# Hand-over from the shared-expert phase to the routed-expert phase: last row stores, first row gathers, and the semaphore between them

A Trainium2 kernel in raw Bass, reviewed for correctness before it was run.

## The reference

~~~python
import numpy as np
import jax
import jax.numpy as jnp
def _softmax(x, axis=-1):
    return jax.nn.softmax(x, axis=axis)
def _gelu(x):
    return jax.nn.gelu(x, approximate=True)
def _silu(x):
    return jax.nn.silu(x)
def _sigmoid(x):
    return jax.nn.sigmoid(x)
def _layernorm(x, axis=-1, eps=1e-05):
    m = jnp.mean(x, axis=axis, keepdims=True)
    v = jnp.var(x, axis=axis, keepdims=True)
    return (x - m) / jnp.sqrt(v + eps)
def _scatter_add(tgt, idx, src, axis=0):
    return tgt.at[idx].add(src)
def _segment_sum(src, seg, n):
    return jax.ops.segment_sum(src, seg, n)
kernel_name = 'mk_seq_preln_d1_jaxref_r4_bbcf32'
def setup_inputs(seed: int=0):
    np.random.seed(seed)
    _w = jnp.asarray
    def _L0_attn_setup():
        import jax, jax.numpy as jnp
        import numpy as np
        B, S, D_IN = (2, 512, 512)
        D_OUT, DL, H = (512, 128, 16)
        DH = D_OUT // H
        key = jax.random.key(seed)
        ks = jax.random.split(key, 20)
        g = lambda k, shp: jax.random.normal(k, shp, dtype=jnp.float32) * 0.02
        return {'x': jax.random.normal(ks[0], (B, S, D_IN), dtype=jnp.float32), 'wq_w': g(ks[1], (D_IN, D_OUT)), 'wq_b': g(ks[2], (D_OUT,)), 'wk_w': g(ks[3], (D_IN, D_OUT)), 'wk_b': g(ks[4], (D_OUT,)), 'wkl_w': g(ks[5], (D_OUT, DL)), 'wkl_b': g(ks[6], (DL,)), 'wv_w': g(ks[7], (D_IN, D_OUT)), 'wv_b': g(ks[8], (D_OUT,)), 'wvl_w': g(ks[9], (D_OUT, DL)), 'wvl_b': g(ks[10], (DL,)), 'upk_w': g(ks[11], (H, DL, DH)), 'upk_b': g(ks[12], (H, DH)), 'upv_w': g(ks[13], (H, DL, DH)), 'upv_b': g(ks[14], (H, DH)), 'wo_w': g(ks[15], (D_OUT, D_OUT)), 'wo_b': g(ks[16], (D_OUT,))}
    _L0_attn_in = _L0_attn_setup()
    def _L0_ffn_setup():
        import jax, jax.numpy as jnp
        import numpy as np
        NUM_EXPERTS = 8
        TOP_K = 2
        ROUTED_SCALE = 1.0
        D_MODEL = 512
        D_FFN = 352
        key = jax.random.key(seed)
        ks = jax.random.split(key, 8)
        s = 0.02
        return {'hidden_states': jax.random.normal(ks[0], (2, 256, D_MODEL), jnp.float32), 'gate_w': jax.random.normal(ks[1], (NUM_EXPERTS, D_MODEL), jnp.float32) * s, 'w_gate': jax.random.normal(ks[2], (NUM_EXPERTS, D_MODEL, D_FFN), jnp.float32) * s, 'w_up': jax.random.normal(ks[3], (NUM_EXPERTS, D_MODEL, D_FFN), jnp.float32) * s, 'w_down': jax.random.normal(ks[4], (NUM_EXPERTS, D_FFN, D_MODEL), jnp.float32) * s, 'sw_gate': jax.random.normal(ks[5], (D_MODEL, D_FFN), jnp.float32) * s, 'sw_up': jax.random.normal(ks[6], (D_MODEL, D_FFN), jnp.float32) * s, 'sw_down': jax.random.normal(ks[7], (D_FFN, D_MODEL), jnp.float32) * s}
    _L0_ffn_in = _L0_ffn_setup()
    _d = {'L0_attn_x': _L0_attn_in['x'], 'L0_attn_wq_w': _L0_attn_in['wq_w'], 'L0_attn_wq_b': _L0_attn_in['wq_b'], 'L0_attn_wk_w': _L0_attn_in['wk_w'], 'L0_attn_wk_b': _L0_attn_in['wk_b'], 'L0_attn_wkl_w': _L0_attn_in['wkl_w'], 'L0_attn_wkl_b': _L0_attn_in['wkl_b'], 'L0_attn_wv_w': _L0_attn_in['wv_w'], 'L0_attn_wv_b': _L0_attn_in['wv_b'], 'L0_attn_wvl_w': _L0_attn_in['wvl_w'], 'L0_attn_wvl_b': _L0_attn_in['wvl_b'], 'L0_attn_upk_w': _L0_attn_in['upk_w'], 'L0_attn_upk_b': _L0_attn_in['upk_b'], 'L0_attn_upv_w': _L0_attn_in['upv_w'], 'L0_attn_upv_b': _L0_attn_in['upv_b'], 'L0_attn_wo_w': _L0_attn_in['wo_w'], 'L0_attn_wo_b': _L0_attn_in['wo_b'], 'L0_ffn_gate_w': _L0_ffn_in['gate_w'], 'L0_ffn_w_gate': _L0_ffn_in['w_gate'], 'L0_ffn_w_up': _L0_ffn_in['w_up'], 'L0_ffn_w_down': _L0_ffn_in['w_down'], 'L0_ffn_sw_gate': _L0_ffn_in['sw_gate'], 'L0_ffn_sw_up': _L0_ffn_in['sw_up'], 'L0_ffn_sw_down': _L0_ffn_in['sw_down']}
    _x0 = _d['L0_attn_x']
    _d['L0_attn_x'] = jax.random.normal(jax.random.fold_in(jax.random.key(seed), 1), (2, 2048, 512), dtype=_x0.dtype)
    del _x0
    return _d
def reference(L0_attn_x, L0_attn_wq_w, L0_attn_wq_b, L0_attn_wk_w, L0_attn_wk_b, L0_attn_wkl_w, L0_attn_wkl_b, L0_attn_wv_w, L0_attn_wv_b, L0_attn_wvl_w, L0_attn_wvl_b, L0_attn_upk_w, L0_attn_upk_b, L0_attn_upv_w, L0_attn_upv_b, L0_attn_wo_w, L0_attn_wo_b, L0_ffn_gate_w, L0_ffn_w_gate, L0_ffn_w_up, L0_ffn_w_down, L0_ffn_sw_gate, L0_ffn_sw_up, L0_ffn_sw_down):
    def _L0_attn_ref(x, wq_w, wq_b, wk_w, wk_b, wkl_w, wkl_b, wv_w, wv_b, wvl_w, wvl_b, upk_w, upk_b, upv_w, upv_b, wo_w, wo_b):
        import jax, jax.numpy as jnp
        import numpy as np
        B, S, D_IN = (2, 512, 512)
        D_OUT, DL, H = (512, 128, 16)
        DH = D_OUT // H
        b, s, _ = x.shape
        k_lat = (x @ wk_w + wk_b) @ wkl_w + wkl_b
        v_lat = (x @ wv_w + wv_b) @ wvl_w + wvl_b
        q = (x @ wq_w + wq_b).reshape(b, s, H, DH).transpose(0, 2, 1, 3)
        k = jnp.einsum('bsl,hld->bhsd', k_lat, upk_w) + upk_b[None, :, None, :]
        v = jnp.einsum('bsl,hld->bhsd', v_lat, upv_w) + upv_b[None, :, None, :]
        scores = jnp.einsum('bhqd,bhkd->bhqk', q, k) / jnp.sqrt(jnp.float32(DH))
        causal = jnp.tril(jnp.ones((s, s), dtype=bool))
        scores = jnp.where(causal[None, None], scores, -jnp.inf)
        attn = jax.nn.softmax(scores, axis=-1)
        out = jnp.einsum('bhqk,bhkd->bhqd', attn, v)
        out = out.transpose(0, 2, 1, 3).reshape(b, s, D_OUT)
        return out @ wo_w + wo_b
    def _L0_ffn_ref(hidden_states, gate_w, w_gate, w_up, w_down, sw_gate, sw_up, sw_down):
        import jax, jax.numpy as jnp
        import numpy as np
        NUM_EXPERTS = 8
        TOP_K = 2
        ROUTED_SCALE = 1.0
        D_MODEL = 512
        D_FFN = 352
        B, S, D = hidden_states.shape
        x = hidden_states.reshape(-1, D)
        T = x.shape[0]
        logits = jnp.einsum('td,ed->te', x.astype(jnp.float32), gate_w)
        probs = jax.nn.softmax(logits, axis=-1)
        topk_w, topk_ids = jax.lax.top_k(probs, TOP_K)
        topk_w = topk_w / jnp.sum(topk_w, axis=-1, keepdims=True)
        gates = jnp.zeros((T, NUM_EXPERTS), jnp.float32).at[jnp.arange(T)[:, None], topk_ids].add(topk_w)
        gates = gates.astype(x.dtype)
        g = jnp.einsum('td,edf->etf', x, w_gate)
        u = jnp.einsum('td,edf->etf', x, w_up)
        h = jax.nn.silu(g) * u
        down = jnp.einsum('etf,efd->etd', h, w_down)
        routed = jnp.einsum('te,etd->td', gates, down)
        routed = routed * ROUTED_SCALE
        shared = jax.nn.silu(x @ sw_gate) * (x @ sw_up) @ sw_down
        out = routed + shared
        return out.reshape(B, S, D)
    x = L0_attn_x
    x = x + _L0_attn_ref(_layernorm(x, axis=-1), L0_attn_wq_w, L0_attn_wq_b, L0_attn_wk_w, L0_attn_wk_b, L0_attn_wkl_w, L0_attn_wkl_b, L0_attn_wv_w, L0_attn_wv_b, L0_attn_wvl_w, L0_attn_wvl_b, L0_attn_upk_w, L0_attn_upk_b, L0_attn_upv_w, L0_attn_upv_b, L0_attn_wo_w, L0_attn_wo_b)
    x = x + _L0_ffn_ref(_layernorm(x, axis=-1), L0_ffn_gate_w, L0_ffn_w_gate, L0_ffn_w_up, L0_ffn_w_down, L0_ffn_sw_gate, L0_ffn_sw_up, L0_ffn_sw_down)
    return x
_drawn_inputs = setup_inputs
def setup_inputs(seed=0):
    import zlib
    import numpy as np
    out = dict(_drawn_inputs(seed))
    spreads = {}
    factors = {'L0_attn_wq_w': 8.0,
     'L0_attn_wq_b': 8.0,
     'L0_attn_wk_w': 8.0,
     'L0_attn_wk_b': 200.0,
     'L0_attn_wkl_w': 8.0,
     'L0_attn_wkl_b': 200.0,
     'L0_attn_wv_w': 8.0,
     'L0_attn_wv_b': 8.0,
     'L0_attn_wvl_w': 8.0,
     'L0_attn_wvl_b': 30.317,
     'L0_attn_upk_w': 8.0,
     'L0_attn_upk_b': 200.0,
     'L0_attn_upv_w': 8.0,
     'L0_attn_upv_b': 48.72,
     'L0_attn_wo_w': 5.837,
     'L0_attn_wo_b': 81.669,
     'L0_ffn_gate_w': 8.0,
     'L0_ffn_w_gate': 8.0,
     'L0_ffn_w_up': 8.0,
     'L0_ffn_w_down': 8.0,
     'L0_ffn_sw_gate': 8.0,
     'L0_ffn_sw_up': 8.0,
     'L0_ffn_sw_down': 8.0}
    for name, (base, spread) in spreads.items():
        noise = np.random.default_rng([zlib.crc32(name.encode()), seed]).standard_normal(out[name].shape)
        drawn = base * np.exp(spread * noise) if base else spread * noise
        out[name] = jnp.asarray(drawn.astype(out[name].dtype))
    for name, factor in factors.items():
        out[name] = (out[name] * factor).astype(out[name].dtype)
    return out
~~~

## The kernel before

This version passed the check below.

Parts that the change does not touch are left out, as marked.

~~~python
from contextlib import ExitStack
import concourse.bass as bass
from concourse import mybir
F32 = mybir.dt.float32
F32R = mybir.dt.float32r
BF16 = mybir.dt.bfloat16
I32 = mybir.dt.int32
U32 = mybir.dt.uint32
ALU = mybir.AluOpType
ACT = mybir.ActivationFunctionType
AX = mybir.AxisListType
P = 128
BATCH, SEQ, D = 2, 2048, 512
T = BATCH * SEQ
H, DH, DL = 16, 32, 128
KD = D // P
CH = 512
NCH = T // CH
CPB = SEQ // CH
TPC = CH // P
EPS = 1e-5
EULER = 2.718281828459045
POS, CNT = 64, 128
E = 8
F = 352
FS = [(0, P), (P, P), (2 * P, F - 2 * P)]
NF = len(FS)
NT = T // P
SLOTS = 512
NB = (2 * T + E * (SLOTS - 1)) // SLOTS
TPB = SLOTS // P
PLACES = E * T + NB * SLOTS
RUN = 87
class Alloc:
    def __init__(self, nc, ctx):
        self.nc, self.ctx = nc, ctx
    def sb(self, name, shape, dt=F32):
        return self.ctx.enter_context(self.nc.sbuf_tensor(name, shape, dt))
    def bank(self, name, cols=512, dt=F32):
        return self.ctx.enter_context(self.nc.psum_tensor(name, [P, cols], dt))
    def sem(self, name):
        return self.ctx.enter_context(self.nc.semaphore(name))
# ... lines 43 to 58 left out
def phase_project(nc, x, w, scratch):
    with ExitStack() as ctx:
# ... lines 61 to 71 left out
        xin = al.sb("a_xin", [P, TPC, D])
        xn = al.sb("a_xn", [P, TPC, D])
        xh, xl = al.sb("a_xh", [P, KD, CH], F32R), al.sb("a_xl", [P, KD, CH], F32R)
        st = al.sb("a_stats", [P, TPC, 6])
# ... lines 76 to 93 left out
        s_split = al.sem("a_weights_split")
        s_x = al.sem("a_x_in")
        s_xfree = al.sem("a_x_read")
        s_stat = al.sem("a_stats_made")
# ... lines 98 to 109 left out
        NP = 2 + KD + KD + TPC
        Q0, K0, V0 = 2, 2 + KD, 2 + 2 * KD
        with nc.Block() as block:
# ... lines 113 to 143 left out
            def _(g):
                make_identity(g, ident, s_id, 0)
                g.memset(mhalf[:], -0.5).then_inc(s_vare, 1)
                def chunk(c, first=False):
                    if not first:
                        g.wait_ge(s_xfree, c)
                    g.dma_start(xin[:], x[bass.ds(c * CH, CH), :].rearrange("(t p) n -> p t n", p=P)).then_inc(s_x, 16)
                    wait_apart(g, s_var, c * TPC + TPC, s_gpass)
                    g.tensor_scalar(vare[:], mv[:, :, 1], EPS, None, ALU.add).then_inc(s_vare, 1)
# ... lines 153 to 196 left out
            def _(v):
                def norm(c, first=False):
                    v.wait_ge(s_x, c * 16 + 16)
                    for t in range(TPC):
                        v.bn_stats(st[:, t], xin[:, t]).then_inc(s_stat, 1)
# ... lines 202 to 207 left out
                    for t in range(TPC):
                        ins = v.tensor_scalar(xn[:, t], xin[:, t], mv[:, t, 0:1], rstd[:, t:t + 1], ALU.subtract, ALU.mult)
                        ins.then_inc(s_xn, 1)
                    v.wait_ge(s_xn, c * TPC + TPC)
# ... lines 212 to 248 left out
            def _(pe):
# ... lines 250 to 271 left out
                def transposes(c, first=False):
                    pe.wait_ge(s_xn, c * TPC + TPC)
                    for k in range(KD):
                        if not first:
                            pe.wait_ge(s_xl, (c - 1) * KD + k + 1)
                        for t in range(TPC):
                            ins = pe.transpose(tb[k][:, t * P:(t + 1) * P], xn[:, t, k * P:(k + 1) * P], ident[:])
                        ins.then_inc(s_t, 1)
                def products(c, js, first=False):
# ... lines 281 to 308 left out
GPB = H // 4
NG = BATCH * GPB
HG = 4
PAIRS = 2
NQ = SEQ // CH
SCALE = 1.0 / DH ** 0.5
ORDER = ((0, 1, 2, 3), (0, 1, 4, 2, 5, 3, 6, 7), (0, 1, 2, 8, 3, 4, 9, 5, 6, 10, 7, 11),
         (0, 1, 2, 12, 3, 4, 5, 13, 6, 7, 8, 14, 9, 10, 11, 15))
ONES_TILES = ((0, 1, 2, 3), (2, 6, 7), (2, 9, 6, 10, 11), (2, 4, 13, 8, 14, 15))
POOL_TILES = tuple(tuple(kt for kt in ORDER[q] if kt not in ONES_TILES[q]) for q in range(NQ))
FINISH = (2, 4, 4, 2)
KRING = 6
# ... lines 321 to 420 left out
def phase_attention(nc, x, w, scratch, ahead, keep):
    units, steps, first_step = attention_steps()
    stream, start, upto, turn_at, turn_step = attention_plan(units, steps, first_step)
    NS, NU = len(steps), len(units)
    NPB, NST, NMX = 8, 3, 3
    KR = HG * DH - DH
    MROW = KR
# ... lines 428 to 462 left out
    with ExitStack() as ctx:
# ... lines 464 to 509 left out
        NCST = 7
        NSET = 3
# ... lines 512 to 872 left out
def phase_shared(nc, x, w, scratch, ahead, keep):
    with ExitStack() as ctx:
# ... lines 875 to 888 left out
        x1k = al.sb("c_x1k", [P, TPC, D])
        xn = al.sb("c_xn", [P, TPC, D])
        st, mv = al.sb("c_stats", [P, TPC, 6]), al.sb("c_mv", [P, TPC, 2])
        vare, rstd = al.sb("c_vare", [P, TPC]), al.sb("c_rstd", [P, TPC])
# ... lines 893 to 898 left out
        lg = al.sb("c_lg", [P, TPC, E])
        rank = al.sb("c_rank", [P, TPC, E])
        region = al.sb("c_region", [P, TPC, E])
        m = [al.sb(f"c_m{n}", [P, TPC]) for n in range(2)]
        r = al.sb("c_r", [P, TPC])
        is_max, ranked, others = al.sb("c_is_max", [P, TPC, E]), al.sb("c_ranked", [P, TPC, E]), al.sb("c_others", [P, TPC, E])
        oh2 = al.sb("c_chosen", [P, 2, TPC, E])
        both = al.sb("c_both", [P, TPC, E], BF16)
        sooner = [al.sb(f"c_sooner{n}", [P, TPC, E], BF16) for n in range(2)]
        above, all_ones = al.sb("c_above", [P, P], BF16), al.sb("c_all_ones", [P, P], BF16)
        euler, gap, ex = al.sb("c_euler", [P, TPC]), al.sb("c_gap", [P, TPC]), al.sb("c_ex", [P, TPC])
        den = al.sb("c_den", [P, TPC])
        place, placed = al.sb("c_place", [P, TPC, E]), al.sb("c_placed", [P, 2, TPC, E])
        slotf, slot = al.sb("c_slotf", [P, 2, TPC]), al.sb("c_slot", [P, NCH, 2, TPC], U32)
        tok = al.sb("c_tok", [P, NT])
        entry = al.sb("c_entry", [P, NCH, 2, TPC, 3], U32)
        pads = al.sb("c_pads", [P, RUN, 3], U32)
        starts = al.sb("c_starts", [P, E, T // SLOTS])
        blk, blk_row = al.sb("c_blk", [P, NB, E]), al.sb("c_blk_row", [P, NB])
        below, nb, endb = al.sb("c_below", [P, E, T // SLOTS]), al.sb("c_nb", [P, E]), al.sb("c_endb", [P, E])
        ended, ended_nb = al.sb("c_ended", [P, NB, E]), al.sb("c_ended_nb", [P, NB, E])
        ebf, sbf, rowf = al.sb("c_ebf", [P, NB]), al.sb("c_sbf", [P, NB]), al.sb("c_rowf", [P, NB])
        scan_ones = al.sb("c_scan_ones", [P, E])
        ab = [al.bank(f"c_ab{n}") for n in range(2)]
        lb = al.bank("c_lb")
        fb = [al.bank(f"c_fb{n}") for n in range(5)]
        s_vpass, s_gpass, s_ppass = al.sem("c_vector_passed"), al.sem("c_pool_passed"), al.sem("c_tensor_passed")
        s_cst = al.sem("c_constants_made")
        s_wh = al.sem("c_weights_high")
        s_wl = al.sem("c_weights_low")
        s_sum = al.sem("c_sums_in")
        s_rs = al.sem("c_reciprocals_made")
        s_rst = al.sem("c_reciprocals_stored")
        s_o = al.sem("c_attention_in")
        s_x = al.sem("c_x_in")
        s_on = al.sem("c_o_normalized")
        s_xw = al.sem("c_xw_made")
        s_oh = al.sem("c_oh_made")
        s_ol = al.sem("c_ol_made")
        s_at = al.sem("c_att_made")
        s_x1 = al.sem("c_x1_made")
        s_x1k = al.sem("c_x1_kept")
        s_stat = al.sem("c_stats_made")
        s_var = al.sem("c_var_made")
        s_vare = al.sem("c_vare_made")
        s_rstd = al.sem("c_rstd_made")
        s_xn = al.sem("c_xn_made")
        s_t = al.sem("c_transposed")
        s_xh = al.sem("c_xh_made")
        s_xl = al.sem("c_xl_made")
        s_lt = al.sem("c_logits_made")
        s_ltc = al.sem("c_logits_copied")
        s_gu = al.sem("c_gate_up_made")
        s_sg = al.sem("c_silu_made")
        s_h = al.sem("c_h_made")
        s_hh = al.sem("c_hh_made")
        s_hl = al.sem("c_hl_made")
        s_dn = al.sem("c_down_made")
        s_acc = al.sem("c_acc_made")
        s_xst = al.sem("c_xn_stored")
        s_ast = al.sem("c_acc_stored")
        s_rc = al.sem("c_route_constants_made")
        s_pad = al.sem("c_pads_stored")
        s_rv = al.sem("c_route_vector_step")
        s_gap = al.sem("c_gap_made")
        s_ex = al.sem("c_exp_made")
        s_both = al.sem("c_choices_made")
        s_pos = al.sem("c_positions_made")
        s_cnt = al.sem("c_counts_made")
        s_slot = al.sem("c_slots_made")
        s_sc = al.sem("c_entries_stored")
        s_map = al.sem("c_blocks_mapped")
        NRC = 16
        with nc.Block() as block:
            @block.sync
            def _(sp):
                sp.dma_start(sums[:], batch_rows(scratch, "sums", 1)).then_inc(s_sum, 16)
                def load(c):
                    sp.wait_ge(s_ol, c)
                    load_attention(sp.dma_start, scratch, c, ahead).then_inc(s_o, 16)
                    sp.wait_ge(s_x1, c * TPC)
                    for ins in load_reciprocals(sp.dma_start, scratch, c, ahead):
                        ins.then_inc(s_o, 16)
                    load_rows(sp.dma_start, x, c, xin).then_inc(s_x, 16)
                def store_rows(c):
                    sp.wait_ge(s_xn, c * TPC + TPC)
                    sp.dma_start(scratch["xn"][bass.ds(c * CH, CH), :].rearrange("(t p) n -> p t n", p=P), xn[:]).then_inc(s_xst, 16)
                def store_acc(c):
                    sp.wait_ge(s_acc, c * TPC + TPC)
                    sp.dma_start(scratch["acc"][bass.ds(c * CH, CH), :].rearrange("(t p) n -> p t n", p=P), acc[:]).then_inc(s_ast, 16)
                def step(c, last=False):
                    if not last:
                        load(c + 2)
                    store_rows(c + 1)
                    store_acc(c)
                load_rows(sp.dma_start, x, 0, xin).then_inc(s_x, 16)
                load(1)
                sp.wait_ge(s_rs, 1)
                sp.dma_start(batch_rows(scratch, "rsum", 1), rsum[:]).then_inc(s_rst, 16)
                sp.wait_ge(s_rst, 16)
                sp.wait_ge(s_rc, NRC)
                run = scratch["table"].rearrange("(r p k) c -> p r (k c)", p=P, k=RUN)
                fill = pads[:].rearrange("p k c -> p (k c)").unsqueeze(1).to_broadcast([P, PLACES // (P * RUN), 3 * RUN])
                sp.dma_start(run, fill).then_inc(s_pad, 16)
                store_rows(0)
                for c in range(NCH - 2):
                    step(c)
                step(NCH - 2, last=True)
                sp.wait_ge(s_map, 1)
                fetch_expert(nc, sp, keep, w, 0, FfnRaw(ahead.raw), keep["weights_in"][0])
                sp.wait_ge(s_sc, NCH * 2 * TPC * 16)
                for b in range(2):
                    fetch_entries(nc, sp, keep, scratch, b, keep["entries_in"][b])
                store_acc(NCH - 1)
                for sem in (s_xst, s_ast):
                    sp.wait_ge(sem, NCH * 16)
            @block.gpsimd
            def _(g):
                g.memset(mhalf[:], -0.5).then_inc(s_cst, 1)
                def normalize(c, first=False):
                    if not first:
                        g.wait_ge(s_o, c * 80)
                    g.tensor_tensor(on[:], oin[:], rin[:], ALU.mult).then_inc(s_on, 1)
                    g.wait_ge(s_x, c * 16 + 16)
                    g.wait_ge(s_on, c + 1)
                    for t in range(TPC):
                        ins = g.tensor_tensor(xw[:, t], xin[:, t], wob[:], ALU.add)
                    ins.then_inc(s_xw, 1)
                def deviation(c):
                    wait_apart(g, s_var, c * TPC + TPC, s_gpass)
                    g.tensor_scalar(vare[:], mv[:, :, 1], EPS, None, ALU.add).then_inc(s_vare, 1)
                    g.wait_ge(s_vare, c + 1)
                    g.tensor_tensor(rstd[:], vare[:], mhalf[:], ALU.pow).then_inc(s_rstd, 1)
                def route_constants():
                    with nc.allow_low_precision(reason="integers below 2^24, ones and zeros in bf16"):
                        g.memset(all_ones[:], 1.0).then_inc(s_rc, 1)
                        g.memset(above[:], 1.0).then_inc(s_rc, 1)
                        g.memset(sooner[0][:, 0], 0.0).then_inc(s_rc, 1)
                        g.memset(euler[:], EULER).then_inc(s_rc, 1)
                        g.memset(scan_ones[:], 1.0).then_inc(s_rc, 1)
                        g.memset(pads[:], 0).then_inc(s_rc, 1)
                        kw = dict(allow_small_or_imprecise_dtypes=True)
                        g.iota(rank[:], [[0, TPC], [-1, E]], base=E, channel_multiplier=0, **kw).then_inc(s_rc, 1)
                        g.iota(region[:], [[0, TPC], [T, E]], base=0, channel_multiplier=0, **kw).then_inc(s_rc, 1)
                        g.iota(starts[:], [[0, E], [SLOTS, T // SLOTS]], base=0, channel_multiplier=0, **kw).then_inc(s_rc, 1)
                        g.iota(blk[:], [[1, NB], [0, E]], base=0, channel_multiplier=0, **kw).then_inc(s_rc, 1)
                        g.iota(blk_row[:], [[SLOTS, NB]], base=0, channel_multiplier=0, **kw).then_inc(s_rc, 1)
                        g.iota(tok[:], [[P, NT]], base=0, channel_multiplier=1, **kw).then_inc(s_rc, 1)
                        g.wait_ge(s_rc, 12)
                        g.affine_select(out=above[:], in_=above[:], compare_op=ALU.is_gt, fill=0.0, base=0,
                                        pattern=[[1, P]], channel_multiplier=-1).then_inc(s_rc, 1)
                        g.memset(pads[:, :, 1], T).then_inc(s_rc, 1)
                        for n in range(2):
                            g.tensor_copy(entry[:, :, n, :, 0:2],
                                          tok[:].rearrange("p (c t) -> p c t", c=NCH).unsqueeze(3).to_broadcast([P, NCH, TPC, 2])).then_inc(s_rc, 1)
                def second_weight(c):
                    g.wait_ge(s_gap, c + 1)
                    if c:
                        g.wait_ge(s_slot, c)
                    g.tensor_tensor(ex[:], euler[:], gap[:], ALU.pow).then_inc(s_ex, 1)
                def place_entries(c):
                    g.wait_ge(s_slot, c + 1)
                    if c == 0:
                        g.wait_ge(s_pad, 16)
                    for n in range(2):
                        for t in range(TPC):
                            at = bass.IndirectOffsetOnAxis(ap=slot[:, c, n, t:t + 1], axis=0)
                            g.indirect_dma_start(out=scratch["table"], in_=entry[:, c, n, t, :], out_offset=at,
                                                 in_offset=None).then_inc(s_sc, 16)
                g.wait_ge(s_cst, 1)
                normalize(0, first=True)
                deviation(0)
                route_constants()
                for c in range(NCH):
                    if c + 1 < NCH:
                        normalize(c + 1)
                    if c:
                        place_entries(c - 1)
                    second_weight(c)
                    if c + 1 < NCH:
                        deviation(c + 1)
                place_entries(NCH - 1)
                g.wait_ge(s_xst, NCH * 16)
                g.wait_ge(s_ol, NCH)
                g.wait_ge(keep["entries_in"][0], 16)
                gather_rows(g, keep, scratch["xn"], 0, keep["x"][0], keep["x_in"][0])
            @block.scalar
            def _(act):
                act.activation(woh[:], wos[:], ACT.Copy).then_inc(s_wh, 1)
                def o_high(c, first=False):
                    act.wait_ge(s_on, c + 1)
                    if not first:
                        act.wait_ge(s_at, c * TPC)
                    act.activation(oh[:], on[:], ACT.Copy).then_inc(s_oh, 1)
                def hidden(c, f, first=False):
                    w = FS[f][1]
                    act.wait_ge(s_gu, (c * NF + f) * 2 + 2)
                    if not first:
                        act.wait_ge(s_h, (c - 1) * NF + f + 1)
                    act.activation(sg[0:w, f], fb[2 * f % 5][0:w, :], ACT.Silu).then_inc(s_sg, 1)
                    act.wait_ge(s_h, c * NF + f + 1)
                    if not first:
                        act.wait_ge(s_dn, c * TPC)
                    act.activation(hh[0:w, f], hf[0:w, f], ACT.Copy).then_inc(s_hh, 1)
                def x_high(c):
                    for k in range(KD):
                        act.wait_ge(s_t, c * KD + k + 1)
                        act.activation(xh[:, k], ab[k % 2][:], ACT.Copy).then_inc(s_xh, 1)
                def keep(c, first=False):
                    if not first:
                        act.wait_ge(s_acc, c * TPC)
                    act.wait_ge(s_x1, c * TPC + TPC)
                    act.activation(x1k[:], x1[:], ACT.Copy).then_inc(s_x1k, 1)
                o_high(0, first=True)
                act.activation(gwh[:], gw[:], ACT.Copy).then_inc(s_wh, 1)
                act.activation(wt.guh[:], wt.gu[:], ACT.Copy).then_inc(s_wh, 1)
                for raw, hi, lo in wt.down_parts():
                    act.activation(hi, raw, ACT.Copy).then_inc(s_wh, 1)
                x_high(0)
                keep(0, first=True)
                def step(c, first=False, last=False):
                    if not last:
                        o_high(c + 1)
                    for f in range(NF):
                        hidden(c, f, first)
                    if not last:
                        x_high(c + 1)
                        keep(c + 1)
                step(0, first=True)
                for c in range(1, NCH - 1):
                    step(c)
                step(NCH - 1, last=True)
            @block.vector
            def _(v):
                def o_low(c, first=False):
                    v.wait_ge(s_oh, c + 1)
                    v.tensor_tensor(ol[:], on[:], f32(oh[:]), ALU.subtract).then_inc(s_ol, 1)
                def residual(c, first=False):
                    v.wait_ge(s_xw, c + 1)
                    if not first:
                        v.wait_ge(s_x1k, c)
                    for t in range(TPC):
                        v.wait_ge(s_at, c * TPC + t + 1)
                        v.tensor_tensor(x1[:, t], ab[t % 2][:], xw[:, t], ALU.add).then_inc(s_x1, 1)
                        v.wait_ge(s_x1, c * TPC + t + 1)
                        v.bn_stats(st[:, t], x1[:, t]).then_inc(s_stat, 1)
# ... lines 1145 to 1147 left out
                def norm(c, first=False):
                    v.wait_ge(s_rstd, c + 1)
                    v.wait_ge(s_var, c * TPC + TPC)
                    if not first:
                        v.wait_ge(s_xst, c * 16)
                        v.wait_ge(s_t, c * KD)
                    for t in range(TPC):
                        v.tensor_scalar(xn[:, t], x1[:, t], mv[:, t, 0:1], rstd[:, t:t + 1], ALU.subtract, ALU.mult).then_inc(s_xn, 1)
                def x_low(c, ks):
                    for k in ks:
# ... lines 1158 to 1173 left out
                def add_shared(c, ts, first=False):
                    v.wait_ge(s_x1k, c + 1)
                    if not first:
                        v.wait_ge(s_ast, c * 16)
                    for t in ts:
                        v.wait_ge(s_dn, c * TPC + t + 1)
# ... lines 1180 to 1276 left out
            def _(pe):
                NFB = 2 * NF + TPC
                def att(c, first=False):
                    pe.wait_ge(s_ol, c + 1)
                    for t in range(TPC):
                        if t >= 2:
# ... lines 1283 to 1289 left out
                def transposes(c, ks):
                    pe.wait_ge(s_xn, c * TPC + TPC)
                    for k in ks:
                        if k >= 2:
                            pe.wait_ge(s_xl, c * KD + k - 1)
                        for t in range(TPC):
                            ins = pe.transpose(ab[k % 2][:, t * P:(t + 1) * P], xn[:, t, k * P:(k + 1) * P], ident[:])
                        ins.then_inc(s_t, 1)
                def logits(c, first=False):
# ... lines 1299 to 1368 left out
                step(NCH - 1, last=True)
def gather_rows(g, keep, rows, b, tile, sem):
    for t in range(TPB):
        at = bass.IndirectOffsetOnAxis(ap=keep["entry"][:, b, t, 0:1], axis=0)
        g.indirect_dma_start(out=tile[:, t, :], in_=rows, out_offset=None, in_offset=at).then_inc(sem, 16)
def fetch_entries(nc, sp, keep, scratch, b, sem):
    at = sp.value_load(keep["place"][0:1, bass.ds(b, 1)], min_val=0, max_val=E * T + (NB - 1) * SLOTS)
    src = scratch["table"][bass.ds(at, SLOTS), :].rearrange("(p t) c -> p t c", t=TPB)
    sp.dma_start(keep["entry"][:, b], src).then_inc(sem, 16)
def fetch_expert(nc, sp, keep, w, b, raw, sem):
    e = sp.value_load(keep["expert"][0:1, bass.ds(b, 1)], min_val=0, max_val=E - 1)
    load_ffn(sp.dma_start, raw, w["w_gate"][bass.ds(e, 1)].rearrange("e d f -> (e d) f"),
             w["w_up"][bass.ds(e, 1)].rearrange("e d f -> (e d) f"),
             w["w_down"][bass.ds(e, 1)].rearrange("e f d -> (e f) d"), sem)
def phase_experts(nc, keep, w, scratch, ahead, out):
    with ExitStack() as ctx:
        al = Alloc(nc, ctx)
        ident = keep["ident"]
        wt = [FfnWeights(al, "e_w0", ahead.raw), FfnWeights(al, "e_w1")]
        xg = keep["x"]
        rows = [al.sb(f"e_rows{n}", [P, TPB, D]) for n in range(2)]
        xh = [al.sb(f"e_xh{n}", [P, KD, SLOTS], F32R) for n in range(2)]
        xl = [al.sb(f"e_xl{n}", [P, KD, SLOTS], F32R) for n in range(2)]
        sg, hf = al.sb("e_sg", [P, NF, SLOTS]), al.sb("e_hf", [P, NF, SLOTS])
        hh, hl = al.sb("e_hh", [P, NF, SLOTS], F32R), al.sb("e_hl", [P, NF, SLOTS], F32R)
        tbk = [al.bank(f"e_tb{n}") for n in range(2)]
        fb = [al.bank(f"e_fb{n}") for n in range(2 * NF)]
        WP = 4
        def parts(n):
            return [(wt[n].gu[:, j], wt[n].guh[:, j], wt[n].gul[:, j]) for j in range(2)] + wt[n].down_parts()
        s_w = keep["weights_in"]
        s_ent = al.sem("e_entries_in")
        s_x = keep["x_in"]
        s_r = [al.sem(f"e_out_rows_in{n}") for n in range(2)]
        s_sc = al.sem("e_out_rows_stored")
        s_wh, s_wl = al.sem("e_weights_high"), al.sem("e_weights_low")
        s_t = al.sem("e_transposed")
        s_xh, s_xl = al.sem("e_xh_made"), al.sem("e_xl_made")
        s_gu, s_sg, s_h = al.sem("e_gate_up_made"), al.sem("e_silu_made"), al.sem("e_h_made")
        s_hh, s_hl = al.sem("e_hh_made"), al.sem("e_hl_made")
        s_dn, s_y = al.sem("e_down_made"), al.sem("e_y_made")
        def over_blocks(step):
            for b in range(NB):
                step(b, b % 2, b == 0, b == NB - 1)
        def turns(b, n):
            return b // 2 + 1
        with nc.Block() as block:
            @block.sync
            def _(sp):
                def fetch(b, n):
                    sp.wait_ge(s_wl, (b - 1) * WP)
                    fetch_expert(nc, sp, keep, w, b, wt[n], s_w[n])
                fetch_expert(nc, sp, keep, w, 1, wt[1], s_w[1])
                for b in range(2, NB):
                    fetch_entries(nc, sp, keep, scratch, b, s_ent)
                for b in range(2, NB):
                    fetch(b, b % 2)
            @block.gpsimd
            def _(g):
                def scatter(b):
                    g.wait_ge(s_y, b * TPB + TPB)
                    for t in range(TPB):
                        at = bass.IndirectOffsetOnAxis(ap=keep["entry"][:, b, t, 1:2], axis=0)
                        g.indirect_dma_start(out=out, in_=rows[b % 2][:, t, :], out_offset=at, in_offset=None,
                                             bounds_check=T - 1, oob_is_err=False).then_inc(s_sc, 16)
                g.wait_ge(keep["entries_in"][1], 16)
                gather_rows(g, keep, scratch["xn"], 1, xg[1], s_x[1])
                gather_rows(g, keep, out, 0, rows[0], s_r[0])
                for b in range(NB):
                    if b >= 1:
                        scatter(b - 1)
                        g.wait_ge(s_sc, b * TPB * 16)
                        gather_rows(g, keep, out, b, rows[b % 2], s_r[b % 2])
                    if b + 2 < NB:
                        if b == 0:
                            g.wait_ge(s_ent, (NB - 2) * 16)
                        g.wait_ge(s_t, (b + 1) * KD)
                        gather_rows(g, keep, scratch["xn"], b + 2, xg[b % 2], s_x[b % 2])
                scatter(NB - 1)
                g.wait_ge(s_sc, NB * TPB * 16)
            @block.scalar
            def _(act):
                def split(b, n, some, first=False):
                    act.wait_ge(s_w[n], turns(b, n) * 64)
                    if not first:
                        act.wait_ge(s_dn, (b - 1) * TPB)
                    for raw, hi, lo in parts(n)[some]:
                        act.activation(hi, raw, ACT.Copy).then_inc(s_wh, 1)
                def x_high(b, n, ks):
                    for k in ks:
                        act.wait_ge(s_t, b * KD + k + 1)
                        act.activation(xh[n][:, k], tbk[k % 2][:], ACT.Copy).then_inc(s_xh, 1)
                def hidden(b, f, first):
                    width = FS[f][1]
                    act.wait_ge(s_gu, (b * NF + f) * 2 + 2)
                    if not first:
                        act.wait_ge(s_h, (b - 1) * NF + f + 1)
                    act.activation(sg[0:width, f], fb[2 * f][0:width, :], ACT.Silu).then_inc(s_sg, 1)
                    act.wait_ge(s_h, b * NF + f + 1)
                    if not first:
                        act.wait_ge(s_dn, b * TPB)
                    act.activation(hh[0:width, f], hf[0:width, f], ACT.Copy).then_inc(s_hh, 1)
                def step(b, n, first, last):
                    for f in range(NF):
                        hidden(b, f, first)
                        if not last:
                            if f:
                                x_high(b + 1, 1 - n, range(2 * f - 2, 2 * f))
                            split(b + 1, 1 - n, slice(f, f + 1 if f < 2 else WP), first)
                split(0, 0, slice(0, WP), True)
                x_high(0, 0, range(KD))
                over_blocks(step)
            @block.vector
            def _(v):
                def split(b, n, some):
                    for j, (raw, hi, lo) in list(enumerate(parts(n)))[some]:
                        v.wait_ge(s_wh, b * WP + j + 1)
                        v.tensor_tensor(lo, raw, f32(hi), ALU.subtract).then_inc(s_wl, 1)
                def x_low(b, n, ks):
                    for k in ks:
                        v.wait_ge(s_xh, b * KD + k + 1)
                        v.tensor_tensor(xl[n][:, k], tbk[k % 2][:], f32(xh[n][:, k]), ALU.subtract).then_inc(s_xl, 1)
                def hidden(b, f):
                    width = FS[f][1]
                    v.wait_ge(s_sg, b * NF + f + 1)
                    v.tensor_tensor(hf[0:width, f], sg[0:width, f], fb[2 * f + 1][0:width, :], ALU.mult).then_inc(s_h, 1)
                    v.wait_ge(s_hh, b * NF + f + 1)
# ... lines 1496 to 1510 left out
                over_blocks(step)
            @block.tensor
            def _(pe):
                def transposes(b, n, ks, first=False):
                    pe.wait_ge(s_x[n], turns(b, n) * TPB * 16)
                    for k in ks:
                        if k >= 2 or not first:
                            pe.wait_ge(s_xl, b * KD - 1 + k)
                        for t in range(TPB):
                            ins = pe.transpose(tbk[k % 2][:, t * P:(t + 1) * P], xg[n][:, t, k * P:(k + 1) * P], ident[:])
                        ins.then_inc(s_t, 1)
                def step(b, n, first, last):
                    pe.wait_ge(s_wl, b * WP + WP)
                    pe.wait_ge(s_xl, b * KD + KD)
                    for f in range(NF):
                        for which in range(2):
                            j = 2 * f + which
                            if j < TPB and not first:
                                pe.wait_ge(s_y, (b - 1) * TPB + j + 1)
                            gate_up(nc, fb[j][:], wt[n], which, f, xh[n], xl[n]).then_inc(s_gu, 1)
                        if f and not last:
                            transposes(b + 1, 1 - n, range(2 * f - 2, 2 * f))
                    pe.wait_ge(s_hl, b * NF + NF - 1)
                    for t in range(TPB):
                        down(nc, fb[t][:], wt[n], hh, hl, t, range(NF - 1))
                    pe.wait_ge(s_hl, b * NF + NF)
                    for t in range(TPB):
                        down(nc, fb[t][:], wt[n], hh, hl, t, [NF - 1]).then_inc(s_dn, 1)
                transposes(0, 0, range(KD), True)
                over_blocks(step)
INS = ['L0_attn_x', 'L0_attn_wq_w', 'L0_attn_wq_b', 'L0_attn_wk_w', 'L0_attn_wk_b', 'L0_attn_wkl_w', 'L0_attn_wkl_b',
       'L0_attn_wv_w', 'L0_attn_wv_b', 'L0_attn_wvl_w', 'L0_attn_wvl_b', 'L0_attn_upk_w', 'L0_attn_upk_b',
       'L0_attn_upv_w', 'L0_attn_upv_b', 'L0_attn_wo_w', 'L0_attn_wo_b', 'L0_ffn_gate_w', 'L0_ffn_w_gate',
       'L0_ffn_w_up', 'L0_ffn_w_down', 'L0_ffn_sw_gate', 'L0_ffn_sw_up', 'L0_ffn_sw_down']
def program(nc, ins, out):
    w = {n.split("_", 2)[2]: ap for n, ap in ins.items()}
    x = ins['L0_attn_x'].rearrange("b s d -> (b s) d")
    out = out.rearrange("b s d -> (b s) d")
    def dram(name, shape, dt=F32):
        return nc.dram_tensor(name, shape, dt, kind="Internal").ap()
    scratch = {
        "qh": dram("scr_qh", (NCH, D, CH)), "ql": dram("scr_ql", (NCH, D, CH)),
        "kh": dram("scr_kh", (NCH, D, CH)), "kl": dram("scr_kl", (NCH, D, CH)),
        "v": dram("scr_v", (NCH, CH, D)),
        "oT": dram("scr_oT", (NCH, D, CH)), "sums": dram("scr_sums", (NCH, H, CH)),
        "rsum": dram("scr_rsum", (NCH, H, CH)), "xn": dram("scr_xn", (T, D)), "acc": out,
        "table": dram("scr_table", (PLACES, 3), U32),
    }
    phase_project(nc, x, w, scratch)
    with ExitStack() as ctx:
        al = Alloc(nc, ctx)
        ahead = Ahead(al)
        keep = {
            "ident": al.sb("ident", [P, P]),
            "expert": al.sb("expert", [P, NB], I32),
            "place": al.sb("place", [P, NB], I32),
            "entry": al.sb("entry", [P, NB, TPB, 3], U32),
            "x": [tile[:].rearrange("p k n -> p (k n)").rearrange("p (t n) -> p t n", t=TPB) for tile in (ahead.oin, ahead.rin)],
            "x_in": [al.sem(f"e_rows_in{n}") for n in range(2)],
            "entries_in": [al.sem(f"e_first_entries_in{n}") for n in range(2)],
            "weights_in": [al.sem(f"e_weights_in{n}") for n in range(2)],
        }
        phase_attention(nc, x, w, scratch, ahead, keep)
        phase_shared(nc, x, w, scratch, ahead, keep)
        phase_experts(nc, keep, w, scratch, ahead, out)
_OUTS = [((BATCH, SEQ, D), 'float32')]
def kernel(**inputs):
    import numpy as _np
    import concourse.bacc as _bacc
    from concourse import mybir as _mybir
    from concourse.bass_utils import run_bass_kernel_spmd as _run
    nc = _bacc.Bacc("TRN2", target_bir_lowering=False, num_devices=1)
    arrays, ins = {}, {}
    for name in INS:
        a = _np.ascontiguousarray(inputs[name])
        arrays[f"in_{name}_dram"] = a
        ins[name] = nc.dram_tensor(f"in_{name}_dram", a.shape, _mybir.dt.from_np(a.dtype), kind="ExternalInput").ap()
    shape, dtype = _OUTS[0]
    out = nc.dram_tensor("out_0_dram", shape, _mybir.dt.from_np(_np.dtype(dtype)), kind="ExternalOutput").ap()
    program(nc, ins, out)
    r = _run(nc, [arrays], core_ids=[0])
    return r.results[0]["out_0_dram"]
~~~

## The change

The change lets the routed-expert phase begin without waiting at the end of the shared phase for the last rows of `out` to land. The store semaphore moves into `keep` as `out_stored`, so it outlives the shared phase, and Pool waits on it just before it first gathers from `out`. Both opening gathers of normalized rows now sit together at the head of the expert phase's Pool stream. The last store should then overlap with weight splitting and the first transposes.

~~~diff
--- before.py
+++ after.py
@@ -955,9 +955,9 @@
         s_hl = al.sem("c_hl_made")
         s_dn = al.sem("c_down_made")
         s_acc = al.sem("c_acc_made")
         s_xst = al.sem("c_xn_stored")
-        s_ast = al.sem("c_acc_stored")
+        s_ast = keep["out_stored"]
         s_rc = al.sem("c_route_constants_made")
         s_pad = al.sem("c_pads_stored")
         s_rv = al.sem("c_route_vector_step")
         s_gap = al.sem("c_gap_made")
@@ -1009,10 +1009,9 @@
                 sp.wait_ge(s_sc, NCH * 2 * TPC * 16)
                 for b in range(2):
                     fetch_entries(nc, sp, keep, scratch, b, keep["entries_in"][b])
                 store_acc(NCH - 1)
-                for sem in (s_xst, s_ast):
-                    sp.wait_ge(sem, NCH * 16)
+                sp.wait_ge(s_xst, NCH * 16)
             @block.gpsimd
             def _(g):
                 g.memset(mhalf[:], -0.5).then_inc(s_cst, 1)
                 def normalize(c, first=False):
@@ -1077,12 +1076,8 @@
                     second_weight(c)
                     if c + 1 < NCH:
                         deviation(c + 1)
                 place_entries(NCH - 1)
-                g.wait_ge(s_xst, NCH * 16)
-                g.wait_ge(s_ol, NCH)
-                g.wait_ge(keep["entries_in"][0], 16)
-                gather_rows(g, keep, scratch["xn"], 0, keep["x"][0], keep["x_in"][0])
             @block.scalar
             def _(act):
                 act.activation(woh[:], wos[:], ACT.Copy).then_inc(s_wh, 1)
                 def o_high(c, first=False):
@@ -1430,10 +1425,12 @@
                     for t in range(TPB):
                         at = bass.IndirectOffsetOnAxis(ap=keep["entry"][:, b, t, 1:2], axis=0)
                         g.indirect_dma_start(out=out, in_=rows[b % 2][:, t, :], out_offset=at, in_offset=None,
                                              bounds_check=T - 1, oob_is_err=False).then_inc(s_sc, 16)
-                g.wait_ge(keep["entries_in"][1], 16)
-                gather_rows(g, keep, scratch["xn"], 1, xg[1], s_x[1])
+                for b in range(2):
+                    g.wait_ge(keep["entries_in"][b], 16)
+                    gather_rows(g, keep, scratch["xn"], b, xg[b], s_x[b])
+                g.wait_ge(keep["out_stored"], NCH * 16)
                 gather_rows(g, keep, out, 0, rows[0], s_r[0])
                 for b in range(NB):
                     if b >= 1:
                         scatter(b - 1)
@@ -1567,8 +1564,9 @@
             "entry": al.sb("entry", [P, NB, TPB, 3], U32),
             "x": [tile[:].rearrange("p k n -> p (k n)").rearrange("p (t n) -> p t n", t=TPB) for tile in (ahead.oin, ahead.rin)],
             "x_in": [al.sem(f"e_rows_in{n}") for n in range(2)],
             "entries_in": [al.sem(f"e_first_entries_in{n}") for n in range(2)],
+            "out_stored": al.sem("e_shared_rows_stored"),
             "weights_in": [al.sem(f"e_weights_in{n}") for n in range(2)],
         }
         phase_attention(nc, x, w, scratch, ahead, keep)
         phase_shared(nc, x, w, scratch, ahead, keep)
~~~

## The check

The check is the build for the chip, then a run in the instruction-level simulator with its race detector on. The run must end, and the outputs must be finite and agree with the reference within bounds. The ways it can end:

A. it passes
B. a data race: two accesses to the same memory (SBUF, PSUM or DRAM) that nothing orders, a PSUM bank conflict among them
C. a semaphore race: a wait that different increments can meet, or an increment or clear that is not ordered with a wait and can change what the wait sees
D. deadlock or hang: instructions wait on each other for ever, whether the build finds the cycle, the simulator stops, or the run times out
E. NaN or inf turns up in an output or on the way
F. wrong values: finite, but they differ from the reference by more than the check allows
G. a read of memory that was never written or still holds another tile's data, or an access out of bounds
H. the build refuses the kernel: no space, an operand or instruction that the hardware rules do not allow, or a check of the builder such as low-precision accumulation
I. the chip stops the program with an error

## The review, before the run

**Last store of `acc` (highest risk).** `store_acc(NCH - 1)` waits `s_acc >= 32` and issues a 1 MiB DMA that reads SBUF `acc` and writes `scratch["acc"]`, which is `out`. Two things must wait for it: readers of `out`, and anyone who reuses the bytes of `acc`.

- *DRAM side.* Pool now runs `g.wait_ge(keep["out_stored"], NCH * 16)` before `gather_rows(g, keep, out, 0, rows[0], s_r[0])`. Eight stores of 16 give 128, which matches. All scatters into `out` follow on Pool. Safe.
- *SBUF side.* Before, SP waited `s_ast >= 128` inside the block, so the block's end ordered the read of `acc` ahead of every instruction of the next phase. Now SP only waits `s_xst`, then leaves. The DMA may still be reading `acc` when `phase_shared` closes its `ExitStack` and frees its tensors. The Trainium skill's DMA page says that only the full completion count shows a transfer has finished. A block end that joins the engines does not supply that count.

**Who reuses those bytes.** Per partition, `phase_experts` allocates:

- about 34 KiB for `e_w0` high and low parts;
- about 51 KiB for `e_w1` with its raw part;
- 16 KiB each for `rows`, `xh` and `xl`;
- 24 KiB for `sg`, `hf`, `hh` and `hl`.

That is about 157 KiB. The Trainium skill's SBUF page gives about 208 KiB usable, and `ahead` and `keep` persist under both phases. The two phases must share addresses, so an 8 KiB `acc` almost surely lies under some `e_` tensor.

Only `rows` is guarded by the new wait, because its first writes are Pool's gathers from `out` after it. The others start without it:

- ScalarE `split(0, 0, ...)` waits only `s_w[0] >= 64`, whose loads SP issued before the last store.
- SP issues `fetch_expert(nc, sp, keep, w, 1, wt[1], s_w[1])` with no data wait.
- VectorE `split` follows `s_wh`.
- `xh`, `xl`, `sg`, `hf`, `hh` and `hl` follow `s_x[0]`, whose gather Pool issues before its `out_stored` wait.

No chain leads from the completion of the last store to the first of these writes on ScalarE and VectorE.

**Could `acc` be exempt?** Its declaration is in an omitted part. `add_shared` waits `s_ast` before rewriting it. `keep(c)` on ScalarE waits `s_acc` and `s_x1`, not `s_ast`, before rewriting `x1k`, and `norm` waits `s_xst` and `s_t` before `xn`, so `acc` is neither of those. It is harmless if it lies in persistent storage that the expert phase does not write before the full count, wholly under the 16 KiB of `rows`, or above the expert allocations. Nothing shown arranges that.

**Moved gather of block 0.** It needs `xn` rows in DRAM: SP still waits `s_xst >= 128` before the block ends. It needs `keep["x"][0]`, which is `ahead.oin`, to be free: the last normalization and subtraction precede the block's end. It needs entries: `entries_in[b] >= 16` is waited per block. Safe.

**Gather of block 1.** It writes `ahead.rin`, whose uses also end within the shared block. Safe.

**Semaphore counts.** `x_in[0]` gets 4 × 16 = 64 per gather and `turns(0, 0) * TPB * 16` is 64. The `s_x` sequence in the main loop is unchanged. `out_stored` has one producer stream. VectorE's `s_ast >= c * 16` wait serializes consecutive stores, so counts cannot mix. Holding it in `keep` also prevents late increments from reaching a reused semaphore.

**Deadlock.** `out_stored` depends only on a DMA already issued. No cycle.

**Names.** The local `def keep` in the scalar function does not shadow the outer `s_ast = keep["out_stored"]`. Shapes, dtypes, numerics and PSUM use are unchanged.

**Least trust:** the freed SBUF of `acc` after SP's shortened tail wait. Values might survive by timing, but the accesses are unordered, which the race detector should report.

Chances: A 12%, B 81%, C 2%, D 1%, E 0.5%, F 2%, G 0.5%, H 0.5%, I 0.5%.

Forecast: B

## The result

The version failed with a data race.

~~~text
RaceCondition: Single-core race (core 0)
WRITE(e_hh) without proper synchronization with prior op READ(c_acc) that updates e_shared_rows_stored to 128, but this WRITE only waited on e_shared_rows_stored >= 112. The prior op is SDMA packets on HWDGE queue of SP (qSPDynamicHW) engines 0,1,2,3,4,5,6,7,8,9,10,11,12,13,14,15 (#458 on engine 0).
Prior Instruction I-17770 :  SP DMACopy wait:S[c_acc_made]>=32 out=[dt.float32@out_0_dram_set+1835008:[[512, 128], [65536, 4], [1, 512]]] in=[dt.float32@c_acc_set:[[2048, 128], [512, 4], [1, 512]]] queue=qSPDynamicHW mode=Copy oob_is_err=True cce_op=AluOpType.bypass single_packet=False ant_dge_precooked=True  update:S[e_shared_rows_stored]+=16
Current Instruction I-22859 : ACT Activation wait:S[e_h_made]>=1 out=[dt.float32r@e_hh_set:[[1536, 128], [1, 512]]] in=[dt.float32@e_hf_set:[[1536, 128], [1, 512]], 0, 1, 0] func=ActivationFunctionType.Copy  update:S[e_hh_made]++1
~~~

## The repair

A later version passed the same check. Against the failing version:

~~~diff
--- before.py
+++ after.py
@@ -888,19 +888,19 @@
         x1 = al.sb("c_x1", [P, TPC, D])
         x1k = al.sb("c_x1k", [P, TPC, D])
         xn = al.sb("c_xn", [P, TPC, D])
         st, mv = al.sb("c_stats", [P, TPC, 6]), al.sb("c_mv", [P, TPC, 2])
         vare, rstd = al.sb("c_vare", [P, TPC]), al.sb("c_rstd", [P, TPC])
         xh, xl = al.sb("c_xh", [P, KD, CH], F32R), al.sb("c_xl", [P, KD, CH], F32R)
         sg = al.sb("c_sg", [P, NF, CH])
         hf = al.sb("c_hf", [P, NF, CH])
         hh, hl = al.sb("c_hh", [P, NF, CH], F32R), al.sb("c_hl", [P, NF, CH], F32R)
-        acc = al.sb("c_acc", [P, TPC, D])
+        acc = ahead.wos
         lgT = al.sb("c_lgT", [E, CH])
         lg = al.sb("c_lg", [P, TPC, E])
         rank = al.sb("c_rank", [P, TPC, E])
         region = al.sb("c_region", [P, TPC, E])
         m = [al.sb(f"c_m{n}", [P, TPC]) for n in range(2)]
         r = al.sb("c_r", [P, TPC])
         is_max, ranked, others = al.sb("c_is_max", [P, TPC, E]), al.sb("c_ranked", [P, TPC, E]), al.sb("c_others", [P, TPC, E])
         oh2 = al.sb("c_chosen", [P, 2, TPC, E])
         both = al.sb("c_both", [P, TPC, E], BF16)
@@ -1375,19 +1375,19 @@
     load_ffn(sp.dma_start, raw, w["w_gate"][bass.ds(e, 1)].rearrange("e d f -> (e d) f"),
              w["w_up"][bass.ds(e, 1)].rearrange("e d f -> (e d) f"),
              w["w_down"][bass.ds(e, 1)].rearrange("e f d -> (e f) d"), sem)
 def phase_experts(nc, keep, w, scratch, ahead, out):
     with ExitStack() as ctx:
         al = Alloc(nc, ctx)
         ident = keep["ident"]
         wt = [FfnWeights(al, "e_w0", ahead.raw), FfnWeights(al, "e_w1")]
         xg = keep["x"]
-        rows = [al.sb(f"e_rows{n}", [P, TPB, D]) for n in range(2)]
+        rows = [ahead.wos, al.sb("e_rows1", [P, TPB, D])]
         xh = [al.sb(f"e_xh{n}", [P, KD, SLOTS], F32R) for n in range(2)]
         xl = [al.sb(f"e_xl{n}", [P, KD, SLOTS], F32R) for n in range(2)]
         sg, hf = al.sb("e_sg", [P, NF, SLOTS]), al.sb("e_hf", [P, NF, SLOTS])
         hh, hl = al.sb("e_hh", [P, NF, SLOTS], F32R), al.sb("e_hl", [P, NF, SLOTS], F32R)
         tbk = [al.bank(f"e_tb{n}") for n in range(2)]
         fb = [al.bank(f"e_fb{n}") for n in range(2 * NF)]
         WP = 4
         def parts(n):
             return [(wt[n].gu[:, j], wt[n].guh[:, j], wt[n].gul[:, j]) for j in range(2)] + wt[n].down_parts()
~~~

## Which parts matter

Each of these was run through the same check:

- only the part of the repair at lines 897 to 897 (from `acc = al.sb("c_acc", [P, TPC, D])`) of the failing version: passed the check
- only the part of the repair at lines 1384 to 1384 (from `rows = [al.sb(f"e_rows{n}", [P, TPB, D]) for n in range(2)]`) of the failing version: failed with a data race ("RaceCondition: Single-core race (core 0) / WRITE(e_hl) without proper synchronization with prior op READ(c_acc) that updates e_shared_rows_stored to 128, but this WRITE only waited on e_shared_rows_stored >= 112. The prior op is SDMA packets on HWDGE queue of SP (qSPDynamicHW) engines 0,1,2,3,4,5,6,7,8,9,10,11,12,13,14,15 (#458 on engine 0). / Prior Instruction I-17770 :  SP DMACopy wait:S[c_acc_made]>=32 out=[dt.float32@out_0_dram_set+1835008:[[512, 128], [65536, 4], [1, 512]]] in=[dt.float32@c_acc_set:[[2048, 128], [512, 4], [1, 512]]] queue=qSPDynamic")

## Why

**The fault.** The change removed SP's last wait on `s_ast`. In the version before, SP ended with `for sem in (s_xst, s_ast): sp.wait_ge(sem, NCH * 16)`. Now it ends with `sp.wait_ge(s_xst, NCH * 16)`. The replacement, `g.wait_ge(keep["out_stored"], NCH * 16)`, stands on Pool in the next phase. It orders Pool's later accesses to the rows of `out` in DRAM, but not the expert-phase writes that do not follow it, some of which go to SBUF bytes that the last store may still be reading.

**The store in the message.** The DMA waits on `c_acc_made` reaching 32, which is 7 × 4 + 4. It writes `out` from element 1835008, which is 7 × 512 × 512. So it is `store_acc(NCH - 1)`, the eighth store, and it takes the semaphore from 112 to 128.

**The write in the message.** The ScalarE instruction waits on `e_h_made` reaching 1. In `hidden` that wait is `b * NF + f + 1`, so `b` is 0 and `f` is 0. The write is `act.activation(hh[0:width, f], hf[0:width, f], ACT.Copy)` for the first block.

**The order of events.**

1. SP issues the last store from `acc`, sees `s_xst` at 128 and leaves the block.
2. When the kernel was built, `phase_shared` had closed its `ExitStack` and freed `acc`.
3. The build then allocated the tensors of `phase_experts`, and `e_hh` landed on bytes of `c_acc`.
4. Pool gathers block 0 into `xg[0]` before it waits on `out_stored`. The transposes, the gate and up products, the SiLU and the multiply follow from that gather.
5. ScalarE writes `hh`. Its `s_dn` wait is skipped on the first block, and nothing on its path has seen 128.

The 112 that the checker credits to ScalarE equals 7 × 16. That matches a wait of the form `v.wait_ge(s_ast, c * 16)` in `add_shared` for the last chunk, which covers only the seven earlier stores.

**What the repair does.** The line `acc = ahead.wos` is enough: that part alone passed. `ahead` is allocated in `program`'s own stack, so its storage outlives the shared phase and no `e_` tensor is allocated over it. The last store may still be in flight, but with that line alone no shown line of the expert phase writes those bytes. This is a cure: the conflicting reuse is gone, and the early start that the change sought is kept in the code (no timing is shown).

The line `rows = [ahead.wos, al.sb("e_rows1", [P, TPB, D])]` does not remove the race. Alone it failed again, now with `e_hl` over `c_acc`. A likely reading is that removing one 8 KiB tensor (4 × 512 × 4 bytes) moved the later tensors down. In the full repair this line reuses the persistent 8 KiB for `rows[0]`. That is safe because Pool first writes `rows[0]` after its wait for 128.

Putting the `s_ast` wait back on SP in the failing version should also order the reuse, at the price of the overlap (not run).

**Not involved.** The counts of `out_stored` agree: eight stores of 16 against a wait for 128. The moved gathers of `xn` raised no complaint in the run with the line for `acc` alone.

**Not settled.** Addresses are not printed. Each report names one overlapping tensor, so other `e_` tensors may also have lain on `acc`. Why `ahead.wos` is free before the first write of `acc` depends on lines left out; the passing runs support it.

## On a chip

The hazard is real on a chip: if the last store were still reading `acc` when ScalarE writes `e_hh`, rows of the last chunk of `out` could be corrupted without an error. The Trainium skill's page "DMA: Bandwidth & Descriptors" makes the full semaphore count the sign that a transfer has finished. The gather, transposes and matmuls before that write give the store time, so damage may be rare; no run on a chip is shown.

## The review in hindsight

The review was right in letter and cause. The deciding step was to split the dropped wait into two duties, "*DRAM side*" and "*SBUF side*", and to see that Pool's new wait serves only the first. It then went through the first writers of the expert tensors and noted that `hh` among others follows `s_x[0]`, "whose gather Pool issues before its `out_stored` wait". That is the path of the reported write to `e_hh`.

One step stayed an estimate: "so an 8 KiB `acc` almost surely lies under some `e_` tensor". The review added up about 157 KiB for the expert phase but could not place `acc`, whose declaration was left out. It stated that gap, and named persistent storage as one of three exemptions; the repair uses exactly that one.

## What to carry to other kernels

When a wait at the end of a phase is moved later or to another engine, list everything it ordered: the destination of the DMA and also its SBUF source. The bytes of a source tensor freed at a scope's end can be given to a tensor that is written while the DMA still reads them, and the end of a block did not supply the missing order here. Check that every later write to those bytes, on any engine or other DMA queue, is ordered after the full count: for instance through a completion wait before the free that all engines are joined behind, or by placing the source in storage that outlives the transfer and ordering each later writer of it after that count. Changing the layout of the later phase alone did not remove the race: the reported collision went from `e_hh` to `e_hl`.
